# Moving one more cross-attention score head per sequence into the early group, on TensorE and VectorE

A Trainium2 kernel in raw Bass, reviewed for correctness before it was run.

## The reference

~~~python
import numpy as np
import jax
import jax.numpy as jnp
def _softmax(x, axis=-1):
    return jax.nn.softmax(x, axis=axis)
def _gelu(x):
    return jax.nn.gelu(x, approximate=True)
def _silu(x):
    return jax.nn.silu(x)
def _sigmoid(x):
    return jax.nn.sigmoid(x)
def _layernorm(x, axis=-1, eps=1e-05):
    m = jnp.mean(x, axis=axis, keepdims=True)
    v = jnp.var(x, axis=axis, keepdims=True)
    return (x - m) / jnp.sqrt(v + eps)
def _scatter_add(tgt, idx, src, axis=0):
    return tgt.at[idx].add(src)
def _segment_sum(src, seg, n):
    return jax.ops.segment_sum(src, seg, n)
kernel_name = 'mk_xattn_seq_d1_seqx_r4_0c7efa'
def setup_inputs(seed: int=0):
    np.random.seed(seed)
    _w = jnp.asarray
    def _rec_inputs():
        import jax
        import jax.numpy as jnp
        _rk = jax.random.key(seed)
        x = -0.0001233 + 1 * jax.random.normal(jax.random.fold_in(_rk, 1), (32, 100, 320), jnp.float32)
        _lenS = 100 - jax.random.randint(jax.random.fold_in(_rk, 7), (32,), 0, max(1, 100 // 4) + 1, jnp.int32)
        _lenS2 = 361 - jax.random.randint(jax.random.fold_in(_rk, 8), (32,), 0, max(1, 361 // 4) + 1, jnp.int32)
        _ctx_768P = jax.random.normal(jax.random.fold_in(_rk, 11), (32, 16, 192), jnp.float32)
        _ctx_768c = jax.random.dirichlet(jax.random.fold_in(_rk, 511), 0.3 * jnp.ones((16,), jnp.float32), (32, 361))
        _ctx_768t = jnp.einsum('bsk,bkd->bsd', _ctx_768c, _ctx_768P)
        _ctx_768t = _ctx_768t * jax.lax.rsqrt(jnp.mean(jnp.square(_ctx_768t)) + 1e-12) * 0.953939
        ctx_768 = 0.00272024 + 0.999456 * (_ctx_768t + 0.3 * jax.random.normal(jax.random.fold_in(_rk, 611), (32, 361, 192), jnp.float32))
        return (x, ctx_768)
    x, ctx_768 = _rec_inputs()
    def _L0_xattn_setup():
        import jax, jax.numpy as jnp
        import numpy as np
        D = 320
        H = 20
        DH = D // H
        CTX = 192
        FF_IN = 4 * D
        EPS = 1e-05
        def _ln(x, g, b):
            m = jnp.mean(x, axis=-1, keepdims=True)
            v = jnp.mean(jnp.square(x - m), axis=-1, keepdims=True)
            return (x - m) * jax.lax.rsqrt(v + EPS) * g + b
        def _attn(x, ctx, wq, wk, wv, wo, bo, heads):
            b, n, _ = x.shape
            j = ctx.shape[1]
            dh = wq.shape[1] // heads
            scale = dh ** (-0.5)
            q = (x @ wq).reshape(b, n, heads, dh).transpose(0, 2, 1, 3)
            k = (ctx @ wk).reshape(b, j, heads, dh).transpose(0, 2, 1, 3)
            v = (ctx @ wv).reshape(b, j, heads, dh).transpose(0, 2, 1, 3)
            sim = jnp.einsum('bhid,bhjd->bhij', q, k) * scale
            a = jax.nn.softmax(sim, axis=-1)
            out = jnp.einsum('bhij,bhjd->bhid', a, v)
            out = out.transpose(0, 2, 1, 3).reshape(b, n, heads * dh)
            return out @ wo + bo
        key = jax.random.key(seed)
        ks = jax.random.split(key, 24)
        r = lambda k, shp, s: jax.random.normal(k, shp, dtype=jnp.float32) * s
        d = {'x': r(ks[0], (8, 256, D), 1.0), 'context': r(ks[1], (8, 77, CTX), 1.0), 'heads': H, 'n1_g': jnp.ones((D,), jnp.float32), 'n1_b': jnp.zeros((D,), jnp.float32), 'q1': r(ks[2], (D, D), D ** (-0.5)), 'k1': r(ks[3], (D, D), D ** (-0.5)), 'v1': r(ks[4], (D, D), D ** (-0.5)), 'o1_w': r(ks[5], (D, D), D ** (-0.5)), 'o1_b': jnp.zeros((D,), jnp.float32), 'n2_g': jnp.ones((D,), jnp.float32), 'n2_b': jnp.zeros((D,), jnp.float32), 'q2': r(ks[6], (D, D), D ** (-0.5)), 'k2': r(ks[7], (CTX, D), CTX ** (-0.5)), 'v2': r(ks[8], (CTX, D), CTX ** (-0.5)), 'o2_w': r(ks[9], (D, D), D ** (-0.5)), 'o2_b': jnp.zeros((D,), jnp.float32), 'n3_g': jnp.ones((D,), jnp.float32), 'n3_b': jnp.zeros((D,), jnp.float32), 'ff_w1': r(ks[10], (D, 2 * FF_IN), D ** (-0.5)), 'ff_b1': jnp.zeros((2 * FF_IN,), jnp.float32), 'ff_w2': r(ks[11], (FF_IN, D), FF_IN ** (-0.5)), 'ff_b2': jnp.zeros((D,), jnp.float32)}
        return d
    _L0_xattn_all = _L0_xattn_setup()
    _L0_xattn_in = {k: v for k, v in _L0_xattn_all.items() if k in ('n1_g', 'n1_b', 'q1', 'k1', 'v1', 'o1_w', 'o1_b', 'n2_g', 'n2_b', 'q2', 'k2', 'v2', 'o2_w', 'o2_b', 'n3_g', 'n3_b', 'ff_w1', 'ff_b1', 'ff_w2', 'ff_b2')}
    del _L0_xattn_all
    return {'x': x, 'ctx_768': ctx_768, 'L0_xattn_n1_g': _L0_xattn_in['n1_g'], 'L0_xattn_n1_b': _L0_xattn_in['n1_b'], 'L0_xattn_q1': _L0_xattn_in['q1'], 'L0_xattn_k1': _L0_xattn_in['k1'], 'L0_xattn_v1': _L0_xattn_in['v1'], 'L0_xattn_o1_w': _L0_xattn_in['o1_w'], 'L0_xattn_o1_b': _L0_xattn_in['o1_b'], 'L0_xattn_n2_g': _L0_xattn_in['n2_g'], 'L0_xattn_n2_b': _L0_xattn_in['n2_b'], 'L0_xattn_q2': _L0_xattn_in['q2'], 'L0_xattn_k2': _L0_xattn_in['k2'], 'L0_xattn_v2': _L0_xattn_in['v2'], 'L0_xattn_o2_w': _L0_xattn_in['o2_w'], 'L0_xattn_o2_b': _L0_xattn_in['o2_b'], 'L0_xattn_n3_g': _L0_xattn_in['n3_g'], 'L0_xattn_n3_b': _L0_xattn_in['n3_b'], 'L0_xattn_ff_w1': _L0_xattn_in['ff_w1'], 'L0_xattn_ff_b1': _L0_xattn_in['ff_b1'], 'L0_xattn_ff_w2': _L0_xattn_in['ff_w2'], 'L0_xattn_ff_b2': _L0_xattn_in['ff_b2']}
def reference(x, ctx_768, L0_xattn_n1_g, L0_xattn_n1_b, L0_xattn_q1, L0_xattn_k1, L0_xattn_v1, L0_xattn_o1_w, L0_xattn_o1_b, L0_xattn_n2_g, L0_xattn_n2_b, L0_xattn_q2, L0_xattn_k2, L0_xattn_v2, L0_xattn_o2_w, L0_xattn_o2_b, L0_xattn_n3_g, L0_xattn_n3_b, L0_xattn_ff_w1, L0_xattn_ff_b1, L0_xattn_ff_w2, L0_xattn_ff_b2):
    import jax
    import jax.numpy as jnp
    def _L0_xattn_ref(x, context, heads, n1_g, n1_b, q1, k1, v1, o1_w, o1_b, n2_g, n2_b, q2, k2, v2, o2_w, o2_b, n3_g, n3_b, ff_w1, ff_b1, ff_w2, ff_b2):
        import jax, jax.numpy as jnp
        import numpy as np
        D = 320
        H = 20
        DH = D // H
        CTX = 192
        FF_IN = 4 * D
        EPS = 1e-05
        def _ln(x, g, b):
            m = jnp.mean(x, axis=-1, keepdims=True)
            v = jnp.mean(jnp.square(x - m), axis=-1, keepdims=True)
            return (x - m) * jax.lax.rsqrt(v + EPS) * g + b
        def _attn(x, ctx, wq, wk, wv, wo, bo, heads):
            b, n, _ = x.shape
            j = ctx.shape[1]
            dh = wq.shape[1] // heads
            scale = dh ** (-0.5)
            q = (x @ wq).reshape(b, n, heads, dh).transpose(0, 2, 1, 3)
            k = (ctx @ wk).reshape(b, j, heads, dh).transpose(0, 2, 1, 3)
            v = (ctx @ wv).reshape(b, j, heads, dh).transpose(0, 2, 1, 3)
            sim = jnp.einsum('bhid,bhjd->bhij', q, k) * scale
            a = jax.nn.softmax(sim, axis=-1)
            out = jnp.einsum('bhij,bhjd->bhid', a, v)
            out = out.transpose(0, 2, 1, 3).reshape(b, n, heads * dh)
            return out @ wo + bo
        h1 = _ln(x, n1_g, n1_b)
        x = _attn(h1, h1, q1, k1, v1, o1_w, o1_b, heads) + x
        h2 = _ln(x, n2_g, n2_b)
        x = _attn(h2, context, q2, k2, v2, o2_w, o2_b, heads) + x
        h3 = _ln(x, n3_g, n3_b)
        proj = h3 @ ff_w1 + ff_b1
        a, g = jnp.split(proj, 2, axis=-1)
        ff = a * jax.nn.gelu(g, approximate=False) @ ff_w2 + ff_b2
        return ff + x
    x = _L0_xattn_ref(x, ctx_768, 20, L0_xattn_n1_g, L0_xattn_n1_b, L0_xattn_q1, L0_xattn_k1, L0_xattn_v1, L0_xattn_o1_w, L0_xattn_o1_b, L0_xattn_n2_g, L0_xattn_n2_b, L0_xattn_q2, L0_xattn_k2, L0_xattn_v2, L0_xattn_o2_w, L0_xattn_o2_b, L0_xattn_n3_g, L0_xattn_n3_b, L0_xattn_ff_w1, L0_xattn_ff_b1, L0_xattn_ff_w2, L0_xattn_ff_b2)
    return x
_drawn_inputs = setup_inputs
def setup_inputs(seed=0):
    import zlib
    import numpy as np
    out = dict(_drawn_inputs(seed))
    spreads = {'L0_xattn_n1_g': (1.0, 0.2),
     'L0_xattn_n1_b': (0.0, 0.1),
     'L0_xattn_o1_b': (0.0, 0.1),
     'L0_xattn_n2_g': (1.0, 0.2),
     'L0_xattn_n2_b': (0.0, 0.371),
     'L0_xattn_o2_b': (0.0, 0.1),
     'L0_xattn_n3_g': (1.0, 0.2),
     'L0_xattn_n3_b': (0.0, 0.1),
     'L0_xattn_ff_b1': (0.0, 0.1),
     'L0_xattn_ff_b2': (0.0, 0.1)}
    factors = {}
    for name, (base, spread) in spreads.items():
        noise = np.random.default_rng([zlib.crc32(name.encode()), seed]).standard_normal(out[name].shape)
        drawn = base * np.exp(spread * noise) if base else spread * noise
        out[name] = jnp.asarray(drawn.astype(out[name].dtype))
    for name, factor in factors.items():
        out[name] = (out[name] * factor).astype(out[name].dtype)
    return out
~~~

## The kernel before

This version passed the check below.

Parts that the change does not touch are left out, as marked.

~~~python
from contextlib import ExitStack
import concourse.bass as bass
from concourse import mybir
F32 = mybir.dt.float32
F32R = mybir.dt.float32r
BF16 = mybir.dt.bfloat16
ALU = mybir.AluOpType
ACT = mybir.ActivationFunctionType
AX_X = mybir.AxisListType.X
B, N, D = 32, 100, 320
H, DH = 20, 16
J, C = 361, 192
FF = 1280
EPS = 1e-5
SCALE = DH ** -0.5
P = 128
U = 2
NT = B // U
SL = 6
KS = SL * DH
KM = KS + 3
JT = [(0, 120), (120, 120), (240, 121)]
JP = 362
G, HG = 4, 5
DVE_STEPS = {"first": 8, "body": 16, "last": 8}
POOL_STEPS = {"first": 21, "body": 44, "last": 23}
HB = 10
D1 = DH + 1
QH = 4
HC = H // QH
XB = [(0, 3), (3, HC)]
STEPS = {"first": [(None, None, 0), (None, 0, 1)], "body": [(0, 1, 0), (1, 0, 1)],
         "last": [(0, 1, None), (1, None, None)]}
NW = 3
EARLY = 8
NPT = 6
OF_CROSS, OF_NEXT = ("m2t", "o2x", "o2t", "o2"), ("h1", "q1", "k1", "v1", "q1t", "k1t")
def work_jobs(x, s, c):
    order = [("m1t", 0), ("m1t", 1), ("kc", 0), ("vc", 0), ("h1", 0), ("q1", 0), ("kc", 1), ("vc", 1),
             ("o1x", 0), ("o1x", 1), ("k1", 0), ("o1t", 0), ("v1", 0), ("m2t", 0), ("m2t", 1), ("o1", 0),
             ("kc", 2), ("vc", 2), ("h2", 0), ("q2", 0), ("kct", 0), ("kct", 1), ("kct", 2), ("kct", 3),
             ("q2t", 0), ("q2t", 1), ("kct", 4), ("kct", 5), ("q1t", 0), ("q1t", 1), ("o2x", 0), ("o2x", 1),
             ("k1t", 0), ("k1t", 1), ("kct", 6), ("kct", 7), ("o2t", 0), ("kct", 8), ("kct", 9), ("o2", 0)]
    whose = {kind: x if kind in OF_CROSS else c if kind in OF_NEXT else s for kind, _ in order}
    return [(kind, whose[kind], i) for kind, i in order if whose[kind] is not None]
def score_jobs(x, s, c):
    cross = [] if x is None else [(2, x, hd) for hd in range(H)]
    own = [] if s is None else [(1, s, g) for g in range(G)]
    coming = [] if s is None else [(2, s, hd) for hd in range(EARLY)]
    return own[:2] + cross[EARLY:9] + own[2:] + cross[9:] + coming
def exp_jobs(x, s, c):
    return ([] if s is None else [(1, s, g, 0) for g in range(G)]) + \
        ([] if x is None else [(2, x, g, j) for g in range(G) for j in range(3)])
def pv_jobs(x, s, c):
    return ([] if s is None else [(1, s, g) for g in range(G)]) + ([] if x is None else [(2, x, g) for g in range(G)])
class Plan:
    def __init__(self, name):
        def over(jobs):
            return [job for step in STEPS[name] for job in jobs(*step)]
        self.name = name
        self.work, self.score, self.exp, self.pv = over(work_jobs), over(score_jobs), over(exp_jobs), over(pv_jobs)
        self.work_at = {job: (i % NW, i // NW) for i, job in enumerate(self.work)}
        self.score_at = {job: (i % 2, i // 2) for i, job in enumerate(self.score)}
        self.exp_at = {job: i for i, job in enumerate(self.exp)}
    def on_work(self, k):
        return sum(1 for b, _ in self.work_at.values() if b == k)
    def ahead(self, kind, u):
        return int(self.name == "body" and (kind in OF_NEXT or kind not in OF_CROSS and u == 0))
    def pv_before(self, job):
        i = self.exp_at[job] - NPT
        return self.pv.index(self.exp[i][:3]) + 1 if i >= 0 else 0
FIRST, BODY, LAST = Plan("first"), Plan("body"), Plan("last")
class When:
    def __init__(self, plan, t, ahead=0):
        self.plan, self.t, self.ahead = plan, t, ahead
def moments(plan, t):
    return [(When(plan, t), x, When(plan, t, plan.ahead("kc", s)), s, When(plan, t, plan.ahead("h1", c)), c)
            for x, s, c in STEPS[plan.name]]
def rows3(w):
    return [(0, P, 0, w[0:P]), (0, P, 1, w[P:2 * P]), (0, 64, 2, w[2 * P:D]), (64, P, 2, w[2 * P:D])]
def rows2(w):
    return [(0, P, 0, w[0:P]), (0, 64, 1, w[P:C]), (64, P, 1, w[P:C])]
def build(nc, x, ctxT, n1_g, n1_b, q1, k1, v1, o1_w, o1_b, n2_g, n2_b, q2, k2, v2, o2_w, o2_b,
          n3_g, n3_b, ff_w1, ff_b1, ff_w2, ff_b2, out):
    x2_dram = nc.dram_tensor("x2_dram", [B * N, D], F32).ap()
    attention_phase(nc, x, ctxT, n1_g, n1_b, (q1, k1, v1), o1_w, o1_b, n2_g, n2_b, q2, k2, v2, o2_w, o2_b,
                    x2_dram.rearrange("(b n) d -> b n d", n=N))
    feed_forward_phase(nc, x2_dram, n3_g, n3_b, ff_w1, ff_b1, ff_w2, ff_b2, out.rearrange("b n d -> (b n) d"))
def attention_phase(nc, x, ctxT, n1_g, n1_b, qkv1, o1_w, o1_b, n2_g, n2_b, q2, k2, v2, o2_w, o2_b, x2_dram):
    with ExitStack() as ctx:
        def sb(name, shape, dt=F32):
            return ctx.enter_context(nc.sbuf_tensor(name, shape, dt))
        names = {"q1": (qkv1[0], 3), "k1": (qkv1[1], 3), "v1": (qkv1[2], 3), "kc": (k2, 2), "vc": (v2, 2),
                 "o1": (o1_w, 3), "q2": (q2, 3), "o2": (o2_w, 3)}
        whi = {k: sb(f"w_{k}_hi", [P, kt, D], F32R) for k, (_, kt) in names.items()}
        wlo = {k: sb(f"w_{k}_lo", [P, kt, D], F32R) for k, (_, kt) in names.items()}
        vectors = {"n1_g": n1_g, "n1_b": n1_b, "n2_g": n2_g, "n2_b": n2_b, "o1_b": o1_b, "o2_b": o2_b}
        vec = {k: sb(f"{k}_rows", [N, D]) for k in vectors}
        identf = sb("identf", [P, P])
        identb = sb("identb", [P, P], BF16)
        neg_half, eps, one = sb("neg_half", [P, 1]), sb("eps", [P, 1]), sb("one", [P, 1])
        def two(name, shape, dt=F32):
            return [sb(f"{name}{u}", shape, dt) for u in range(U)]
        kT = two("kT", [KM, H, N], BF16)
        kcT = two("kcT", [KM, H, JP], BF16)
        vs = two("vs", [N, H, D1])
        vc = two("vc", [JT[2][1], 3, H, D1])
        with ExitStack() as prep:
            raw = {k: prep.enter_context(nc.sbuf_tensor(f"w_{k}_raw", [P, kt, D], F32))
                   for k, (_, kt) in names.items()}
            weight_landed = {k: prep.enter_context(nc.semaphore(f"w_{k}_landed")) for k in names}
            vectors_landed = prep.enter_context(nc.semaphore("vectors_landed"))
            whi_made = prep.enter_context(nc.semaphore("whi_made"))
            ident_step = prep.enter_context(nc.semaphore("ident_step"))
# ... lines 115 to 178 left out
        work = [ctx.enter_context(nc.psum_tensor(f"work{i}", [P, 512], F32)) for i in range(NW)]
        score = [ctx.enter_context(nc.psum_tensor(f"score{i}", [P, 512], F32)) for i in range(2)]
        expin = [ctx.enter_context(nc.psum_tensor(f"expin{i}", [P, 512], F32)) for i in range(2)]
        attn = ctx.enter_context(nc.psum_tensor("attn", [P, 512], F32))
        PER, START, BEFORE = {}, {}, {}
        def sem(name, per, first=0):
            s = ctx.enter_context(nc.semaphore(name))
# ... lines 186 to 293 left out
        def _(pe):
# ... lines 295 to 354 left out
            def score_bank(w, job):
# ... lines 356 to 360 left out
                a, u, i = plan.score[n]
                before = When(w.plan, w.t, plan.ahead("kc" if a == 1 or i < EARLY else "o2", u) - back)
                pe.wait_ge(max_made[u], at(before, max_made[u], (a - 1) * G + i + 1))
            def self_scores(w, u, g):
# ... lines 365 to 387 left out
            def scores_for_exp(w, a, u, g, jt):
                e = w.plan.exp_at[a, u, g, jt]
                pe.wait_ge(probs_made, at(w, probs_made, max(e - 1, 0)))
                pe.wait_ge(mT_made[u], at(w, mT_made[u], (a - 1) * 2 + (g * HG + HG - 1) // HB + 1))
                j0, n = JT[jt] if a == 2 else (0, N)
                keys = kcT if a == 2 else kT
                for i in range(HG):
                    hd = g * HG + i
                    mm = pe.matmul(expin[e % 2][0:n, i * N:(i + 1) * N], keys[u][:, hd, j0:j0 + n],
                                   qT[u][:, hd, :], start=True, stop=True)
                mm.then_inc(exp_ready[e % 2], 1)
            def times_v(w, a, u, g):
                if g == 0:
                    if a == 1:
                        pe.wait_ge(v_made[u], at(w, v_made[u], 1))
                    else:
                        pe.wait_ge(vc_made[u], at(w, vc_made[u], 3))
                tiles = range(3) if a == 2 else range(1)
                pe.wait_ge(probs_made, at(w, probs_made, w.plan.exp_at[a, u, g, tiles[-1]] + 1))
                for some in (range(QH), range(QH, HG)):
                    for jt in tiles:
                        for i in some:
                            hd = g * HG + i
                            n = JT[jt][1] if a == 2 else N
                            v = vc[u][0:n, jt, hd, :] if a == 2 else vs[u][:, hd, :]
                            p0, c0 = 32 * (hd % QH), N * (hd // QH)
                            mm = pe.matmul(attn[p0:p0 + D1, c0:c0 + N], v,
                                           probs[w.plan.exp_at[a, u, g, jt] % NPT][0:n, i * N:(i + 1) * N],
                                           start=(jt == 0), stop=(jt == tiles[-1]))
                mm.then_inc(pv_made, 1)
            def transpose_outputs(w, a, u):
                pe.wait_ge(pv_copied[u], at(w, pv_copied[u], a))
                for i, (c0, c1) in enumerate(XB):
                    job = (f"o{a}x", u, i)
                    fill(w, job)
                    for c in range(c0, c1):
                        mm = pe.transpose(wbank(w, job)[0:N, (c - c0) * P:(c - c0 + 1) * P], pv[u][:, c * N:(c + 1) * N],
                                          identf[:])
                    done(w, mm, job)
            def step(now, x, then, s, after, c):
                def cross(first, end):
                    for hd in range(first, end if x is not None else first):
                        cross_scores(now, x, hd)
                def early(first, end):
                    for hd in range(first, end if s is not None else first):
                        pe.wait_ge(q2T_made[s], at(then, q2T_made[s], 1))
                        cross_scores(then, s, hd)
                if x is not None:
                    pe.wait_ge(q2T_made[x], at(now, q2T_made[x], 2))
                def own_scores(first, end):
                    for g in range(first, end if s is not None else first):
                        pe.wait_ge(q1T_made[s], at(then, q1T_made[s], g // 2 + 1))
                        pe.wait_ge(kT_made[s], at(then, kT_made[s], g // 2 + 1))
                        self_scores(then, s, g)
                def context_stacks(first, end):
                    for i in range(first, end if s is not None else first):
                        pe.wait_ge(stack_c_made[s], at(then, stack_c_made[s], 3))
                        transpose_context_stack(then, s, i)
                own_scores(0, 2)
                cross(EARLY, 9)
                own_scores(2, 4)
                cross(9, 11)
                if s is not None:
                    transpose_max(then, 1, s)
                cross(11, 12)
                if s is not None:
                    project_context(then, s, 0, "kc")
                cross(12, 13)
                if s is not None:
                    project_context(then, s, 0, "vc")
                    scores_for_exp(then, 1, s, 0, 0)
                cross(13, 14)
                if s is not None:
                    scores_for_exp(then, 1, s, 1, 0)
                if c is not None:
                    pe.wait_ge(h_made[c], at(after, h_made[c], 1))
                    transpose_features(after, ("h1", c, 0), c)
                cross(14, 15)
                if s is not None:
                    pe.wait_ge(pv_copied[s], at(then, pv_copied[s], 0))
                    times_v(then, 1, s, 0)
                    scores_for_exp(then, 1, s, 2, 0)
                cross(15, 16)
                if s is not None:
                    times_v(then, 1, s, 1)
                    scores_for_exp(then, 1, s, 3, 0)
                if c is not None:
                    project(after, ("q1", c, 0), c, "q1", 1, halves=(0,))
                cross(16, 17)
                if c is not None:
                    project(after, ("q1", c, 0), c, "q1", 1, halves=(1,))
                if s is not None:
                    times_v(then, 1, s, 2)
                cross(17, 18)
                if s is not None:
                    times_v(then, 1, s, 3)
                    project_context(then, s, 1, "kc")
                cross(18, 19)
                if s is not None:
                    project_context(then, s, 1, "vc")
                cross(19, 20)
                if s is not None:
                    transpose_outputs(then, 1, s)
                if c is not None:
                    project(after, ("k1", c, 0), c, "k1", 1)
                if s is not None:
                    pe.wait_ge(o_normed[s], at(then, o_normed[s], 2))
                    transpose_features(then, ("o1t", s, 0), s)
                if c is not None:
                    project(after, ("v1", c, 0), c, "v1", 1)
                if x is not None:
                    transpose_max(now, 2, x)
                    scores_for_exp(now, 2, x, 0, 0)
                    scores_for_exp(now, 2, x, 0, 1)
                if s is not None:
                    project(then, ("o1", s, 0), s, "o1", 2)
                    project_context(then, s, 2, "kc")
                    project_context(then, s, 2, "vc")
                if x is not None:
                    scores_for_exp(now, 2, x, 0, 2)
                    scores_for_exp(now, 2, x, 1, 0)
                    if s is not None:
                        pe.wait_ge(pv_copied[s], at(then, pv_copied[s], 1))
                    else:
                        pe.wait_ge(pv_copied[1 - x], at(now, pv_copied[1 - x], 2))
                    times_v(now, 2, x, 0)
                    scores_for_exp(now, 2, x, 1, 1)
                    scores_for_exp(now, 2, x, 1, 2)
                if s is not None:
                    pe.wait_ge(h_made[s], at(then, h_made[s], 2))
                    transpose_features(then, ("h2", s, 0), s)
                if x is not None:
                    scores_for_exp(now, 2, x, 2, 0)
                    times_v(now, 2, x, 1)
                    scores_for_exp(now, 2, x, 2, 1)
                if s is not None:
                    project(then, ("q2", s, 0), s, "q2", 3)
                if x is not None:
                    scores_for_exp(now, 2, x, 2, 2)
                context_stacks(0, 2)
                if x is not None:
                    scores_for_exp(now, 2, x, 3, 0)
                    times_v(now, 2, x, 2)
                context_stacks(2, 3)
                if x is not None:
                    scores_for_exp(now, 2, x, 3, 1)
                context_stacks(3, 4)
                if x is not None:
                    scores_for_exp(now, 2, x, 3, 2)
                if s is not None:
                    pe.wait_ge(stack_q_made[s], at(then, stack_q_made[s], 2))
                    transpose_stack(then, "q2t", s, stack_q[s])
                context_stacks(4, 5)
                if x is not None:
                    times_v(now, 2, x, 3)
                context_stacks(5, 6)
                if c is not None:
                    pe.wait_ge(stack_q_made[c], at(after, stack_q_made[c], 1))
                    transpose_stack(after, "q1t", c, stack_q[c])
                if x is not None:
                    transpose_outputs(now, 2, x)
                if c is not None:
                    pe.wait_ge(stack_k_made[c], at(after, stack_k_made[c], 1))
                    transpose_stack(after, "k1t", c, stack_k[c])
                early(0, 2)
                context_stacks(6, 7)
                early(2, 4)
                context_stacks(7, 8)
                if x is not None:
                    pe.wait_ge(o_normed[x], at(now, o_normed[x], 4))
                    transpose_features(now, ("o2t", x, 0), x)
                context_stacks(8, 9)
                early(4, 6)
                context_stacks(9, 10)
                early(6, 7)
                if x is not None:
                    project(now, ("o2", x, 0), x, "o2", None)
                early(7, 8)
            start(pe, *work_ready, *score_ready, *exp_ready, pv_made)
            pe.wait_ge(attn_cleared, 1)
            for m in moments(FIRST, 0):
                step(*m)
            for job in FIRST.work[-NW:]:
                pe.wait_ge(*emptied(When(FIRST, 0), job))
            with pe.Fori(0, NT - 1) as t:
                for m in moments(BODY, t):
                    step(*m)
            for m in moments(LAST, NT - 1):
                step(*m)
        @block.vector
        def _(dve):
            links = [0]
            def link(w, ins):
                links[0] += 1
                ins.then_inc(dve_step, 1)
                dve.wait_ge(dve_step, at(w, dve_step, links[0]))
            def centre(w, u, a, src):
                link(w, nc.vector.bn_stats(stats[u][:], src[:]))
                nc.vector.memset(spacer[0:1, :], 0.0)
                nc.vector.bn_aggr(mv[u][:], stats[u][:]).then_inc(stats_made[u], 1)
                dve.wait_ge(stats_made[u], at(w, stats_made[u], a))
                link(w, nc.vector.scalar_tensor_tensor(out=centred[u][:], in0=src[:], scalar=mv[u][:, 0:1],
                                                       in1=vec[f"n{a}_g"][:], op0=ALU.subtract, op1=ALU.mult))
            def normalise(w, u, a):
                b = vec[f"n{a}_b"]
                dve.wait_ge(rstd_made[u], at(w, rstd_made[u], a))
                nc.vector.scalar_tensor_tensor(out=h[u][:, D:D + 64], in0=centred[u][:, 2 * P:D], scalar=rstd[u][:],
                                               in1=b[:, 2 * P:D], op0=ALU.mult, op1=ALU.add)
                nc.vector.scalar_tensor_tensor(out=h[u][:, 0:D], in0=centred[u][:], scalar=rstd[u][:],
                                               in1=b[:], op0=ALU.mult, op1=ALU.add).then_inc(h_made[u], 1)
            def lows(w, job, u, n):
                highs, made = (hi_made[u], lo_made[u]) if n else (o2_hi_made[u], o2_lo_made[u])
                dve.wait_ge(highs, at(w, highs, n or 1))
                v = wbank(w, job)[:, 0:3 * N].rearrange("p (k n) -> p k n", k=3)
                nc.vector.tensor_tensor(t_hi[u][64:P, 2, :], v[64:P, 2, :], t_hi[u][64:P, 2, :].bitcast(F32),
                                        ALU.subtract)
                nc.vector.tensor_tensor(t_lo[u][:], v[:, 0:2, :], t_hi[u][:, 0:2, :].bitcast(F32),
                                        ALU.subtract).then_inc(made, 1)
            def rest(w, job, n, first, dst, made):
                nc.vector.tensor_tensor(heads(dst[:]), heads(wbank(w, job)[0:n, 0:D]), first,
                                        ALU.subtract).then_inc(made, 1)
            def rest_q_of(w, kind, u, n):
                dve.wait_ge(p0_q_made[u], at(w, p0_q_made[u], n))
                rest(w, (kind, u, 0), N, stack_q[u][:, :, 0, :], rest_q[u], rest_q_made[u])
            def rest_c_of(w, u, i):
                dve.wait_ge(p0_c_made[u], at(w, p0_c_made[u], i + 1))
                rest(w, ("kc", u, i), JT[i][1], stack_c[i][:, :, 0, :], rest_c[i], rest_c_made[u])
            def copy_q(w, kind, u, made):
                for i in range(2):
                    job = (kind, u, i)
                    dve.wait_ge(*filled(w, job))
                    nc.vector.tensor_copy(qT[u][0:KS, i * HB:(i + 1) * HB, :],
                                          wbank16(w, job)[0:KS, 0:HB * N].rearrange("p (h n) -> p h n", h=HB))\
                        .then_inc(made, 1)
            def maxima(w, a, u, i):
                k, n = w.plan.score_at[a, u, i]
                dve.wait_ge(score_ready[k], at(w, score_ready[k], n + 1))
                if a == 1:
                    dst, src = neg_max[u][:, i * HG:(i + 1) * HG], \
                        score[k][0:N, 0:HG * N].rearrange("p (h j) -> p h j", h=HG)
                else:
                    dst, src = neg_max[u][:, i:i + 1], score[k][0:N, 0:J]
                nc.vector.tensor_reduce(dst, src, AX_X, ALU.max, negate=True).then_inc(max_made[u], 1)
            def divide(w, a, u):
                for i, (c0, c1) in enumerate(XB):
                    job = (f"o{a}x", u, i)
                    dve.wait_ge(*filled(w, job))
                    h0, h1 = c0 * QH, c1 * QH
                    o = wbank(w, job)[0:N, 0:(c1 - c0) * P].rearrange("p (h d) -> p h d", d=32)
                    link(w, nc.vector.reciprocal(rden[u][:, h0:h1].unsqueeze(2), o[:, :, DH:D1]))
                    r = rden[u][:, h0:h1].unsqueeze(2).broadcast_to([N, h1 - h0, DH])
                    if h1 == H:
                        nc.vector.tensor_tensor(heads(h[u][:, D:D + 64]), o[:, 16 - h0:, 0:DH], r[:, 16 - h0:, :],
                                                ALU.mult)
                    nc.vector.tensor_tensor(heads(h[u][:, h0 * DH:h1 * DH]), o[:, :, 0:DH], r,
                                            ALU.mult).then_inc(o_normed[u], 1)
            def add_residual(w, a, u, dst, made):
                job = (f"o{a}", u, 0)
                dve.wait_ge(*filled(w, job))
                dve.wait_ge(xres_made[u], at(w, xres_made[u], a))
                nc.vector.tensor_tensor(dst[:], wbank(w, job)[0:N, 0:D], xres[u][:], ALU.add).then_inc(made, 1)
            def copy_context(w, u, i):
                job = ("kct", u, i)
                dve.wait_ge(*filled(w, job))
                nc.vector.tensor_copy(kcT[u][0:KS, 2 * i:2 * i + 2, 0:J],
                                      wbank16(w, job)[0:KS, 0:2 * JP].rearrange("p (h j) -> p h j", h=2)[:, :, 0:J])\
                    .then_inc(kcT_odd_made[u], 1)
            def step(now, x, then, s, after, c):
                def early_maxima(first, end):
                    for hd in range(first, end if s is not None else first):
                        maxima(then, 2, s, hd)
                def own_maxima(first, end):
                    for g in range(first, end if s is not None else first):
                        maxima(then, 1, s, g)
                def cross_maxima(first, end):
                    for hd in range(first, end if x is not None else first):
                        maxima(now, 2, x, hd)
                own_maxima(0, 2)
                cross_maxima(EARLY, 9)
                own_maxima(2, 4)
                cross_maxima(9, 11)
                cross_maxima(11, 12)
                if c is not None:
                    dve.wait_ge(x_landed[c], at(after, x_landed[c], 16))
                    centre(after, c, 1, xin[c])
                cross_maxima(12, 13)
                if s is not None:
                    rest_c_of(then, s, 0)
                if c is not None:
                    normalise(after, c, 1)
                cross_maxima(13, 15)
                if c is not None:
                    lows(after, ("h1", c, 0), c, 1)
                cross_maxima(15, 17)
                if c is not None:
                    rest_q_of(after, "q1", c, 1)
                cross_maxima(17, 19)
                if s is not None:
                    rest_c_of(then, s, 1)
                cross_maxima(19, 20)
                if s is not None:
                    divide(then, 1, s)
                if c is not None:
                    dve.wait_ge(p0_k_made[c], at(after, p0_k_made[c], 1))
                    rest(after, ("k1", c, 0), N, stack_k[c][:, :, 0, :], rest_k[c], rest_k_made[c])
                if s is not None:
                    lows(then, ("o1t", s, 0), s, 2)
                if s is not None:
                    add_residual(then, 1, s, x1[s], x1_made[s])
                    dve.wait_ge(x1_made[s], at(then, x1_made[s], 1))
                    centre(then, s, 2, x1[s])
                    rest_c_of(then, s, 2)
                    normalise(then, s, 2)
                    lows(then, ("h2", s, 0), s, 3)
                    rest_q_of(then, "q2", s, 2)
                    copy_context(then, s, 1)
                    copy_context(then, s, 3)
                    copy_q(then, "q2t", s, q2T_made[s])
                    copy_context(then, s, 5)
                if c is not None:
                    copy_q(after, "q1t", c, q1T_made[c])
                if x is not None:
                    divide(now, 2, x)
                early_maxima(0, 4)
                if s is not None:
                    copy_context(then, s, 7)
                if x is not None:
                    lows(now, ("o2t", x, 0), x, None)
                early_maxima(4, 6)
                if s is not None:
                    copy_context(then, s, 9)
                early_maxima(6, 7)
                if x is not None:
                    dve.wait_ge(x2_stored[x], at(now, x2_stored[x], 0))
                    add_residual(now, 2, x, x2[x], x2_made[x])
                early_maxima(7, 8)
            start(dve, dve_step, *kcT_odd_made, *lo_made, *o2_lo_made, *rest_q_made, *rest_k_made, *rest_c_made,
                  *q1T_made, *q2T_made, *max_made, *o_normed, *x1_made, *x2_made)
            nc.vector.memset(attn[:, :], 0.0).then_inc(attn_cleared, 1)
            for m in moments(FIRST, 0):
                step(*m)
            assert links[0] == DVE_STEPS["first"], links
            links[0] = 0
            with dve.Fori(0, NT - 1) as t:
                for m in moments(BODY, t):
                    step(*m)
            assert links[0] == DVE_STEPS["body"], links
            links[0] = 0
            for m in moments(LAST, NT - 1):
                step(*m)
        @block.scalar
        def _(act):
            def high(w, job, u, made):
                act.wait_ge(*filled(w, job))
                nc.scalar.copy(t_hi[u][:], wbank(w, job)[:, 0:3 * N].rearrange("p (k n) -> p k n", k=3))\
                    .then_inc(made, 1)
            def first_q(w, kind, u):
                job = (kind, u, 0)
                act.wait_ge(*filled(w, job))
                src = wbank(w, job)[0:N, 0:D]
                nc.scalar.copy(q_slots(stack_q[u], "last"), heads(src))
                nc.scalar.copy(q_slots(stack_q[u], 0), repeated(src, N, 2)).then_inc(p0_q_made[u], 1)
            def first_k(w, job, n, stack, made):
                act.wait_ge(*filled(w, job))
                nc.scalar.copy(k_slots(stack, 0), repeated(wbank(w, job)[0:n, 0:D], n, 3)).then_inc(made, 1)
            def copy_v(w, job, n, dst, made):
                act.wait_ge(*filled(w, job))
                nc.scalar.copy(dst[:, :, 0:DH], heads(wbank(w, job)[0:n, 0:D])).then_inc(made, 1)
            def context_parts(w, u, i):
                n = JT[i][1]
                first_k(w, ("kc", u, i), n, stack_c[i], p0_c_made[u])
                copy_v(w, ("vc", u, i), n, vc[u][0:n, i], vc_made[u])
            def exponentials(w, a, u, g, jt):
                e = w.plan.exp_at[a, u, g, jt]
                n = JT[jt][1] if a == 2 else N
                act.wait_ge(exp_ready[e % 2], at(w, exp_ready[e % 2], e // 2 + 1))
                act.wait_ge(pv_made, at(w, pv_made, w.plan.pv_before((a, u, g, jt))))
                nc.scalar.activation(probs[e % NPT][0:n, :], expin[e % 2][0:n, 0:HG * N], ACT.Exp,
                                     scale=SCALE).then_inc(probs_made, 1)
            def copy_product(w, a, u):
                act.wait_ge(pv_made, at(w, pv_made, w.plan.pv.index((a, u, G - 1)) + 1))
                nc.scalar.copy(pv[u][:], attn[:, 0:HC * N]).then_inc(pv_copied[u], 1)
            def copy_max(w, a, u):
                for i in range(2):
                    job = (f"m{a}t", u, i)
                    act.wait_ge(*filled(w, job))
                    nc.scalar.copy(qT[u][KS:KM, i * HB:(i + 1) * HB, :],
                                          wbank16(w, job)[KS:KM, 0:HB * N].rearrange("p (h n) -> p h n", h=HB))\
                        .then_inc(mT_made[u], 1)
            def copy_stack(w, kind, u, dst, made):
                for i in range(2):
                    job = (kind, u, i)
                    act.wait_ge(*filled(w, job))
                    nc.scalar.copy(dst[0:KS, i * HB:(i + 1) * HB, :],
                                   wbank16(w, job)[0:KS, 0:HB * N].rearrange("p (h n) -> p h n", h=HB))\
# ... lines 783 to 940 left out
TT = 5
NF = B * N // (P * TT)
FT = FF // P
W = TT * P // 2
FV_STEPS, FP_STEPS = 2 * TT, TT
def feed_forward_phase(nc, x2, n3_g, n3_b, ff_w1, ff_b1, ff_w2, ff_b2, out):
    with ExitStack() as ctx:
        def sb(name, shape, dt=F32):
            return ctx.enter_context(nc.sbuf_tensor(name, shape, dt))
# ... lines 950 to 956 left out
        CB = 640
        with ExitStack() as prep:
            NB1 = 2 * FF // CB
            raw = [prep.enter_context(nc.sbuf_tensor(f"w1_raw{i}", [P, 3, CB], F32)) for i in range(NB1)]
            w2_raw = [prep.enter_context(nc.sbuf_tensor(f"w2_raw{i}", [P, FT // 2, D], F32)) for i in range(2)]
            w1_landed = [prep.enter_context(nc.semaphore(f"w1_landed{i}")) for i in range(NB1)]
            w2_landed = [prep.enter_context(nc.semaphore(f"w2_landed{i}")) for i in range(2)]
            vectors_landed = prep.enter_context(nc.semaphore("vectors3_landed"))
            w_hi_made = prep.enter_context(nc.semaphore("w_hi_made"))
            ident_step = prep.enter_context(nc.semaphore("ident3_step"))
# ... lines 967 to 1022 left out
        turn = [ctx.enter_context(nc.psum_tensor(f"turn{i}", [P, 512], F32)) for i in range(2)]
        ps_a = [ctx.enter_context(nc.psum_tensor(f"ps_a{i}", [P, 512], F32)) for i in range(2)]
        ps_g = [ctx.enter_context(nc.psum_tensor(f"ps_g{i}", [P, 512], F32)) for i in range(2)]
        ps_y = [ctx.enter_context(nc.psum_tensor(f"ps_y{i}", [P, 512], F32)) for i in range(2)]
        PER, START = {}, {}
        def sem(name, per, first=0):
            s = ctx.enter_context(nc.semaphore(name))
# ... lines 1030 to 1037 left out
        NU = 2 * FT
# ... lines 1039 to 1235 left out
_P = "L0_xattn_"
_WEIGHTS = ["n1_g", "n1_b", "q1", "k1", "v1", "o1_w", "o1_b", "n2_g", "n2_b", "q2", "k2", "v2", "o2_w", "o2_b",
            "n3_g", "n3_b", "ff_w1", "ff_b1", "ff_w2", "ff_b2"]
def kernel(**inputs):
# ... lines 1240 to 1247 left out
    args = [nc.dram_tensor(f"in_{name}", a.shape, mybir.dt.from_np(a.dtype), kind="ExternalInput").ap()
            for name, a in arrays.items()]
    out = nc.dram_tensor("out_0", (B, N, D), F32, kind="ExternalOutput").ap()
# ... lines 1251 to 1254 left out
~~~

## The change

The attention phase computes the first few cross-attention score heads of the coming sequence at the end of a step, while the output projection of the current sequence is still finishing. The change raises that early group from eight heads to nine, so that TensorE and VectorE have more independent work at the tail of each step. The score list, the TensorE issue order and the VectorE maxima order are all shifted by one head to match. The remaining cross heads of the next step then start at head 9.

~~~diff
--- before.py
+++ after.py
@@ -31,9 +31,9 @@
 XB = [(0, 3), (3, HC)]
 STEPS = {"first": [(None, None, 0), (None, 0, 1)], "body": [(0, 1, 0), (1, 0, 1)],
          "last": [(0, 1, None), (1, None, None)]}
 NW = 3
-EARLY = 8
+EARLY = 9
 NPT = 6
 OF_CROSS, OF_NEXT = ("m2t", "o2x", "o2t", "o2"), ("h1", "q1", "k1", "v1", "q1t", "k1t")
 def work_jobs(x, s, c):
     order = [("m1t", 0), ("m1t", 1), ("kc", 0), ("vc", 0), ("h1", 0), ("q1", 0), ("kc", 1), ("vc", 1),
@@ -46,9 +46,9 @@
 def score_jobs(x, s, c):
     cross = [] if x is None else [(2, x, hd) for hd in range(H)]
     own = [] if s is None else [(1, s, g) for g in range(G)]
     coming = [] if s is None else [(2, s, hd) for hd in range(EARLY)]
-    return own[:2] + cross[EARLY:9] + own[2:] + cross[9:] + coming
+    return own[:2] + cross[EARLY:10] + own[2:] + cross[10:] + coming
 def exp_jobs(x, s, c):
     return ([] if s is None else [(1, s, g, 0) for g in range(G)]) + \
         ([] if x is None else [(2, x, g, j) for g in range(G) for j in range(3)])
 def pv_jobs(x, s, c):
@@ -443,11 +443,11 @@
                     for i in range(first, end if s is not None else first):
                         pe.wait_ge(stack_c_made[s], at(then, stack_c_made[s], 3))
                         transpose_context_stack(then, s, i)
                 own_scores(0, 2)
-                cross(EARLY, 9)
+                cross(EARLY, 10)
                 own_scores(2, 4)
-                cross(9, 11)
+                cross(10, 11)
                 if s is not None:
                     transpose_max(then, 1, s)
                 cross(11, 12)
                 if s is not None:
@@ -561,9 +561,9 @@
                 context_stacks(9, 10)
                 early(6, 7)
                 if x is not None:
                     project(now, ("o2", x, 0), x, "o2", None)
-                early(7, 8)
+                early(7, 9)
             start(pe, *work_ready, *score_ready, *exp_ready, pv_made)
             pe.wait_ge(attn_cleared, 1)
             for m in moments(FIRST, 0):
                 step(*m)
@@ -662,11 +662,11 @@
                 def cross_maxima(first, end):
                     for hd in range(first, end if x is not None else first):
                         maxima(now, 2, x, hd)
                 own_maxima(0, 2)
-                cross_maxima(EARLY, 9)
+                cross_maxima(EARLY, 10)
                 own_maxima(2, 4)
-                cross_maxima(9, 11)
+                cross_maxima(10, 11)
                 cross_maxima(11, 12)
                 if c is not None:
                     dve.wait_ge(x_landed[c], at(after, x_landed[c], 16))
                     centre(after, c, 1, xin[c])
@@ -719,9 +719,9 @@
                 early_maxima(6, 7)
                 if x is not None:
                     dve.wait_ge(x2_stored[x], at(now, x2_stored[x], 0))
                     add_residual(now, 2, x, x2[x], x2_made[x])
-                early_maxima(7, 8)
+                early_maxima(7, 9)
             start(dve, dve_step, *kcT_odd_made, *lo_made, *o2_lo_made, *rest_q_made, *rest_k_made, *rest_c_made,
                   *q1T_made, *q2T_made, *max_made, *o_normed, *x1_made, *x2_made)
             nc.vector.memset(attn[:, :], 0.0).then_inc(attn_cleared, 1)
             for m in moments(FIRST, 0):
~~~

## The check

The check is the build for the chip, then a run in the instruction-level simulator with its race detector on. The run must end, and the outputs must be finite and agree with the reference within bounds. The ways it can end:

A. it passes
B. a data race: two accesses to the same memory (SBUF, PSUM or DRAM) that nothing orders, a PSUM bank conflict among them
C. a semaphore race: a wait that different increments can meet, or an increment or clear that is not ordered with a wait and can change what the wait sees
D. deadlock or hang: instructions wait on each other for ever, whether the build finds the cycle, the simulator stops, or the run times out
E. NaN or inf turns up in an output or on the way
F. wrong values: finite, but they differ from the reference by more than the check allows
G. a read of memory that was never written or still holds another tile's data, or an access out of bounds
H. the build refuses the kernel: no space, an operand or instruction that the hardware rules do not allow, or a check of the builder such as low-precision accumulation
I. the chip stops the program with an error

## The review, before the run

**Order of the lists.** In a body step `score_jobs` now gives own 0–1, cross 9, own 2–3, cross 10–19, coming 0–8. TensorE issues `own_scores(0, 2)`, `cross(EARLY, 10)`, `own_scores(2, 4)`, `cross(10, 11)` and so on to 20, then `early(0, 2)` through `early(7, 9)`. VectorE follows the same order. Both agree with the plan.

**Operands of head 8.** `early` waits for `q2T_made[s]` at 1, which covers heads 0–9 because `HB = 10`. Head 8 of `kcT` comes from context stack 4, transposed well before `early(7, 9)`. The wait inside `cross_scores` is not shown, but it already serves heads 0–7 in the same place. Safe.

**Counts on `max_made[u]`.** Each sequence still gives 4 + 20 increments in the order own, 0–8, 9–19. The formula `(a - 1) * G + i + 1` still names the right one. The test `i < EARLY` in `score_bank` moves head 8 to the coming trip, as it should. Safe.

**`neg_max` reuse.** Column 8 is now written one step earlier, after the self-attention maxima were transposed. That is the treatment columns 0–7 already had. Safe.

**DVE link counts.** No `link` call was added, so the `DVE_STEPS` asserts hold.

**Score banks.** This place deserves the least trust. `score_at` is `(i % 2, i // 2)` and restarts at 0 in every plan, so the bank sequence joins up only if each preceding plan has an even number of score jobs.
- Body: 2 × (4 + 11 + 9) = 48, even. Its wrap into the next trip and into `LAST` is sound.
- `FIRST`: the step `(None, None, 0)` gives none. The step `(None, 0, 1)` gives 4 own + 9 coming = 13. It used to give 12.

In `FIRST`, coming head 7 is job 11 in `score[1]`, and coming head 8 is job 12 in `score[0]`. Body job 0 is `(1, 1, 0)`, also in `score[0]`.

The visible end of `score_bank` takes the bank's previous job from the plan. For body job 0 that must wrap to body job 46, `(2, 0, 7)`. With `ahead` 1 and `back` 1 at t = 0, the wait is `max_made[0]` ≥ 4 + 7 + 1 = 12 above its starting count.

VectorE reaches 12 when it has reduced head 7 out of `score[1]`. Head 8, still in `score[0]`, is the thirteenth maximum. TensorE may therefore start the self scores of sequence 1 into `score[0]` while VectorE reads head 8 there through `score[k][0:N, 0:J]`.

**Does anything else order the two?**
- The loop `for job in FIRST.work[-NW:]` waits for context stacks 7, 8 and 9 to be emptied. VectorE copies 7 and 9 before `early_maxima(6, 7)`, and stack 8 is no consumer of head 8's maximum.
- `q2T_made[0]` and `q1T_made[1]` come from VectorE copies earlier in the same step. `kT_made[1]` concerns the key stacks.
- None of these follows the maximum of head 8.

The conflict is a TensorE write against a VectorE read in one bank and the same partitions. The Trainium skill's PSUM page says hardware does not arbitrate this.

**`score_ready`.** `FIRST` now increments bank 0 seven times and bank 1 six times. Its declaration is not shown. If the starting count is half of the list, 13 // 2 = 6, body waits on bank 0 pass one job early, which is a second unordered read. If it is counted per bank, only the overwrite remains. Neither case repairs the order. PE alone increments this semaphore, so the fault is in the memory access rather than in competing increments.

**Hang or refusal.** The awaited values are reached under either count. Shapes and operand types are unchanged. A hidden parity assert is possible but not visible.

**Numerics.** Same arithmetic. Wrong maxima could follow from the overwrite, but the race detector should speak first.

Chances: A 4%, B 84%, C 3%, D 3%, E 1%, F 2%, G 1%, H 2%, I 0%.

Forecast: B

## The result

The version failed with a data race.

~~~text
PsumBankConflict: PSUM bank conflict (core 0): PE WRITE(score0) and the earlier DVE READ(score0) both use PSUM bank 3, partitions 0-31, and nothing orders them: the earlier instruction is DVE instruction #83 and engine PE is only synchronized with DVE instructions through #81. Two engines may not access one 2048-byte PSUM bank within the same 32-partition quadrant at the same time, reads included and whether or not their bytes overlap (here partitions 0-99 on DVE and 0-99 on PE): the bank is one single-ported RAM per partition and the hardware does not arbitrate. On trn2 the NEFF runs to completion and NRT reports TRAINIUM_NC_ERROR_TYPE_PSUM_COLLISION (NRT_EXEC_COMPLETED_WITH_ERR, code 1004), a colliding read can return corrupted data and a colliding Activation or DVE write is mostly dropped; measured for every pairing of a PE write, an Activation read or write and a DVE read or write in one block, clean across quadrants and across banks. Order the two with a semaphore wait, or put them on different banks. (neuron-cc's scheduler fences such pairs, in a pass concourse does not run; Tile serializes the accesses to each PSUM bank.)
Prior Instruction I-3228 : DVE TensorReduce wait:S[score_ready0]>=R[DVE_tmp_3225] out=[dt.float32@neg_max1_set:[[20, 100], [1, 5]]] in=[dt.float32@score0_set:[[512, 100], [100, 5], [1, 100]]] op=AluOpType.max axis=AxisListType.X negate=True  update:S[max_made1]++1
Current Instruction I-776 :  PE Matmult wait:S[max_made0]>=R[PE_tmp_773] out=[dt.float32@score0_set:[[512, 100], [1, 100]]] in=[dt.bfloat16@kT1_set:[[2000, 96], [1, 100]], dt.bfloat16@qT1_set:[[2000, 96], [1, 100]]] start_tensor_calc=True stop_tensor_calc=True tile_size=(128, 128) tile_position=(0, 0) 
~~~

## The repair

A later version passed the same check. Against the failing version:

~~~diff
--- before.py
+++ after.py
@@ -26,19 +26,19 @@
 POOL_STEPS = {"first": 21, "body": 44, "last": 23}
 HB = 10
 D1 = DH + 1
 QH = 4
 HC = H // QH
 XB = [(0, 3), (3, HC)]
 STEPS = {"first": [(None, None, 0), (None, 0, 1)], "body": [(0, 1, 0), (1, 0, 1)],
          "last": [(0, 1, None), (1, None, None)]}
 NW = 3
-EARLY = 9
+EARLY = 10
 NPT = 6
 OF_CROSS, OF_NEXT = ("m2t", "o2x", "o2t", "o2"), ("h1", "q1", "k1", "v1", "q1t", "k1t")
 def work_jobs(x, s, c):
     order = [("m1t", 0), ("m1t", 1), ("kc", 0), ("vc", 0), ("h1", 0), ("q1", 0), ("kc", 1), ("vc", 1),
              ("o1x", 0), ("o1x", 1), ("k1", 0), ("o1t", 0), ("v1", 0), ("m2t", 0), ("m2t", 1), ("o1", 0),
              ("kc", 2), ("vc", 2), ("h2", 0), ("q2", 0), ("kct", 0), ("kct", 1), ("kct", 2), ("kct", 3),
              ("q2t", 0), ("q2t", 1), ("kct", 4), ("kct", 5), ("q1t", 0), ("q1t", 1), ("o2x", 0), ("o2x", 1),
              ("k1t", 0), ("k1t", 1), ("kct", 6), ("kct", 7), ("o2t", 0), ("kct", 8), ("kct", 9), ("o2", 0)]
     whose = {kind: x if kind in OF_CROSS else c if kind in OF_NEXT else s for kind, _ in order}
@@ -556,19 +556,19 @@
                 if x is not None:
                     pe.wait_ge(o_normed[x], at(now, o_normed[x], 4))
                     transpose_features(now, ("o2t", x, 0), x)
                 context_stacks(8, 9)
                 early(4, 6)
                 context_stacks(9, 10)
                 early(6, 7)
                 if x is not None:
                     project(now, ("o2", x, 0), x, "o2", None)
-                early(7, 9)
+                early(7, 10)
             start(pe, *work_ready, *score_ready, *exp_ready, pv_made)
             pe.wait_ge(attn_cleared, 1)
             for m in moments(FIRST, 0):
                 step(*m)
             for job in FIRST.work[-NW:]:
                 pe.wait_ge(*emptied(When(FIRST, 0), job))
             with pe.Fori(0, NT - 1) as t:
                 for m in moments(BODY, t):
                     step(*m)
@@ -714,19 +714,19 @@
                 if x is not None:
                     lows(now, ("o2t", x, 0), x, None)
                 early_maxima(4, 6)
                 if s is not None:
                     copy_context(then, s, 9)
                 early_maxima(6, 7)
                 if x is not None:
                     dve.wait_ge(x2_stored[x], at(now, x2_stored[x], 0))
                     add_residual(now, 2, x, x2[x], x2_made[x])
-                early_maxima(7, 9)
+                early_maxima(7, 10)
             start(dve, dve_step, *kcT_odd_made, *lo_made, *o2_lo_made, *rest_q_made, *rest_k_made, *rest_c_made,
                   *q1T_made, *q2T_made, *max_made, *o_normed, *x1_made, *x2_made)
             nc.vector.memset(attn[:, :], 0.0).then_inc(attn_cleared, 1)
             for m in moments(FIRST, 0):
                 step(*m)
             assert links[0] == DVE_STEPS["first"], links
             links[0] = 0
             with dve.Fori(0, NT - 1) as t:
                 for m in moments(BODY, t):
~~~

## Which parts matter

Each of these was run through the same check:

- only the part of the repair at lines 35 to 35 (from `EARLY = 9`) of the failing version: deadlocked ("DeadlockException: Deadlock detected! / simulate(): machine quiescent with 19 timeline(s) still parked — deadlock: /   core 0 I-221: parked on SemWait { wait: SyncWait { sync_type: semaphore, id: 149, ant_name: Some("xres_made1"), wait_mode: sem_ge_reg, wait_value: None, wait_reg: Some("SP_tmp_197") }, receive_overhead_ns: 0 }")
- the repair without its part at lines 565 to 565 (from `early(7, 9)`) of the failing version: deadlocked ("DeadlockException: Deadlock detected! / simulate(): machine quiescent with 19 timeline(s) still parked — deadlock: /   core 0 I-221: parked on SemWait { wait: SyncWait { sync_type: semaphore, id: 149, ant_name: Some("xres_made1"), wait_mode: sem_ge_reg, wait_value: None, wait_reg: Some("SP_tmp_197") }, receive_overhead_ns: 0 }")
- the repair without its part at lines 723 to 723 (from `early_maxima(7, 9)`) of the failing version: deadlocked ("DeadlockException: Deadlock detected! / simulate(): machine quiescent with 19 timeline(s) still parked — deadlock: /   core 0 I-221: parked on SemWait { wait: SyncWait { sync_type: semaphore, id: 149, ant_name: Some("xres_made1"), wait_mode: sem_ge_reg, wait_value: None, wait_reg: Some("SP_tmp_197") }, receive_overhead_ns: 0 }")

## Why

**The lines.** `EARLY = 9` makes the score list of `FIRST` odd. The step `(None, 0, 1)` gives 4 own jobs and 9 coming jobs, 13 in all, where `EARLY = 8` gave 12. Banks come from `self.score_at = {job: (i % 2, i // 2) ...}`, which restarts at 0 in each plan. Head 7 is therefore job 11 in `score[1]`, and head 8 is job 12 in `score[0]`. The first body job, `(1, 1, 0)`, again takes `score[0]`, so two jobs running fall on one bank.

**PE's wait.** The body list has 48 jobs, and its job 46, `(2, 0, 7)`, is the last one on bank 0. For body job 0, `score_bank` thus asks for `max_made0` ≥ 4 + 7 + 1 = 12 above its starting count in the first trip. VectorE gives that with head 7. Head 8 is the thirteenth maximum, and PE does not wait for it.

**VectorE's wait.** The message names a read of five 100-column groups into `neg_max1`. That is a self-attention maximum of sequence 1, not head 8. It ran before PE's matmul, so its wait on `score_ready0` was met too early. PE raises `score_ready0` seven times in `FIRST`. A starting count of 13 // 2 = 6 would make body job 0 wait for 7, which head 8's scores already meet. The declaration is left out, so this formula is inferred.

**The numbers #81 and #83.** In code order head 7, head 8 and `(1, 1, 0)` are consecutive VectorE instructions, because `early_maxima(7, 9)` ends `FIRST` and `own_maxima(0, 2)` opens the body. Read as #81, #82 and #83, they match "only synchronized with DVE instructions through #81". The pair `(2, 0, 9)` and `(1, 1, 3)` has the same spacing, but PE's unordered write for job 0 would come before it.

**The repair.** `EARLY = 10` gives `FIRST` 4 + 10 = 14 jobs, seven per bank. Head 8 stays on bank 0 and head 9 takes bank 1. Body job 46 becomes `(2, 0, 8)`, so PE now waits for 13, the maximum that last read the bank. Half of 14 is also the true count for each bank. This restores both orders; it is a cure and does not merely silence the detector. `cross[EARLY:10]` and both `EARLY, 10` ranges become empty without an edit. `HB = 10` is the limit here, since `early` waits only for the first half of `q2T_made`.

The edits to `early(7, 10)` and `early_maxima(7, 10)` make the engines issue head 9, which the list now contains. The runs of parts show that `EARLY = 10` needs both of them: leaving out either engine's line, or both, deadlocks.

**Those deadlocks.** The cycle below is worked from the code and not shown by the messages. On PE, body job 1 on `score[1]` comes after the place of head 9 and asks for the fourteenth maximum of `max_made0`, which in the plan is head 9's. On VectorE, the point reached is head 9's maximum (when only PE's line is missing) or else `(1, 1, 1)`. Either comes after head 8's maximum, and waits on `score_ready1`, which PE would next raise with job 1. PE waits for a fourteenth maximum of `max_made0`, which VectorE has not given, and VectorE waits for PE's job 1. The message names an SP instruction parked on `xres_made1`, one of 19 parked timelines.

**Not settled.** The exact starting count of `score_ready`, and why the tool named #83 rather than #82. Correcting that count alone would leave head 8's read unordered with PE's write (not run).

## On a chip

Yes, it can do harm: the Trainium skill's PSUM page reports that a TensorE write and a VectorE read that overlap in one bank and quadrant raise a collision error, with the run ending in status 1004, and that colliding reads mostly return wrong data. Whether the two overlap in time on a given run is not shown. The message also shows a maximum taken before PE's write of that bank; how far this would move the output is not shown.

## The review in hindsight

The forecast was right. The deciding step was the parity count: "`FIRST`: the step `(None, None, 0)` gives none. The step `(None, 0, 1)` gives 4 own + 9 coming = 13", followed by PE's wait for 12 while head 8 is the thirteenth maximum. That count fits the #81 boundary that the tool reports.

The review put the weight on the read that the tool did not name, though by the arithmetic that read is unordered too. It made head 8's maximum the main conflict and left the other conditional: "If the starting count is half of the list, 13 // 2 = 6, body waits on bank 0 pass one job early, which is a second unordered read." The tool named that second kind of read, a self-attention maximum that updates `max_made1` and waits on `score_ready0`. The declaration that would have decided the condition is left out, so the review could not close it. Its remark that neither starting count repairs the order holds by the arithmetic, though it was not run.

## What to carry to other kernels

When jobs alternate between two banks by list index and the index restarts in each phase, recount the parity of every phase after changing a job count, the prologue above all, because the steady loop can stay even while the prologue turns odd. At the seam, write down the last job on each bank and compare it with the job that the loop's first wait for that bank names. Check the ready semaphore's starting value as well as the release semaphore, since both can be off by one. When a head is moved between groups, change the list and both engines' ranges together: the partial edits here deadlocked.
